# A change to a kernel

A Trainium2 kernel in Tile for eight cores. Each change is traced through the code before it is run; then its result is given, and at the end why.

## The inputs

From the reference program:

~~~python
kernel_name = 'mk_conv_attn_hybrid_d2_conv_nhwc768_r4_7e7bc7'
~~~

The reference program's inputs, by name, type and shape, before any split over the cores:

~~~text
x: bfloat16 [8, 32, 32, 192]
L0_conv_qkv_w: bfloat16 [192, 576]
L0_conv_qkv_b: bfloat16 [576]
L0_conv_proj_w: bfloat16 [192, 192]
L0_conv_proj_b: bfloat16 [192]
L0_conv_rel_pos_h: bfloat16 [63, 16]
L0_conv_rel_pos_w: bfloat16 [63, 16]
L1_attn_Wq: bfloat16 [192, 192]
L1_attn_bq: bfloat16 [192]
L1_attn_Wk: bfloat16 [192, 192]
L1_attn_bk: bfloat16 [192]
L1_attn_Wv: bfloat16 [192, 192]
L1_attn_bv: bfloat16 [192]
L1_ffn_W1: bfloat16 [16, 192, 192]
L1_ffn_b1: bfloat16 [16, 192]
L1_ffn_W2: bfloat16 [16, 192, 192]
L1_ffn_b2: bfloat16 [16, 192]
L1_ffn_Wg: bfloat16 [16, 192]
L1_ffn_bg: bfloat16 [16]
~~~

## The kernel

This version passes the check below. Parts that the changes do not touch are left out, as marked.

~~~python
import ml_dtypes
import numpy as np
from contextlib import ExitStack
import concourse.bass as bass
from concourse import mybir
from concourse.kernels.custom_comms.mesh import tile_mesh_allgather_device
BF = mybir.dt.bfloat16
F32 = mybir.dt.float32
U32 = mybir.dt.uint32
ACTF = mybir.ActivationFunctionType
OP = mybir.AluOpType
def input_shard_spec():
    return {"x": (("core_a", "core_b", "hbm"), None, None, None)}
def consts_np():
# ... lines 15 to 17 left out
    for kt in range(8):
        for q in range(128):
            m = (q % 4) * 4 + kt % 4
            for j in range(4):
                oha[32 * j + 16 + m, kt, q] = 1.0
    c["oha"] = oha.reshape(128, 1024)
    ohb = np.zeros((128, 128))
    for q in range(128):
# ... lines 26 to 36 stand in the diff
            for hf in range(2):
                for m in range(16):
                    qw, kw = 8 * cc + tt, 4 * hf + m % 4 + 8 * (m // 4)
                    ea[qw - kw + 31, tt, cc, hf, m] = 1.0
    c["ea"] = ea.reshape(63, 1024)
    eb = np.zeros((63, 32, 32))
    for qh in range(32):
# ... lines 44 to 58 stand in the diff
    cnp, gmat = consts_np()
    x = ins["x"]
    out = outs[0]
    with ExitStack() as es:
# ... lines 63 to 72 stand in the diff
        def m32(name="m"):
            return mp.tile([128, 512], F32, tag="m", name=name)
        def m16(name="mb"):
            return mp.tile([128, 1024], BF, tag="m", name=name)
        xsb = sb("xsb", [128, 8, 192])
        xv = x[0].rearrange("h w c -> (h w) c").rearrange("(p t) c -> p t c", p=128)
        def const(name, shape):
            arr = cnp[name].astype(ml_dtypes.bfloat16)
            d = nc.inline_tensor(arr, name="c_" + name)
            t = cp.tile(shape, BF, name="k_" + name)
            return d, t
        ident_d, ident = const("ident", [128, 128])
        SY.dma_start(out=ident[:], in_=ident_d[:])
        SY.dma_start(out=xsb[:, 0:4, :], in_=xv[:, 0:4, :])
        S.dma_start(out=xsb[:, 4:8, :], in_=xv[:, 4:8, :])
# ... lines 88 to 91 left out
        S.dma_start(out=relw[:, :, 0:16], in_=ins["L0_conv_rel_pos_w"][:, :].unsqueeze(1).to_broadcast([63, 4, 16]))
        S.dma_start(out=relh[:, :, 0:16], in_=ins["L0_conv_rel_pos_h"][:, :].unsqueeze(1).to_broadcast([63, 4, 16]))
# ... lines 94 to 97 left out
        w1A = sb("w1A", [128, 576])
        w1B = sb("w1B", [65, 576])
        SY.dma_start(out=w1A[:], in_=ins["L0_conv_qkv_w"][0:128, :])
        SY.dma_start(out=w1B[0:64, :], in_=ins["L0_conv_qkv_w"][128:192, :])
        SY.dma_start(out=w1B[64:65, :], in_=ins["L0_conv_qkv_b"][:].unsqueeze(0))
        gm_d = nc.inline_tensor(gmat.astype(np.float32), name="c_gm")
        gmA = cp.tile([128, 192], F32, name="gmA")
# ... lines 105 to 112 stand in the diff
        SY.dma_start(out=ohb[:], in_=ohb_d[:])
        eps5 = cp.tile([128, 1], F32, name="eps5")
        V.memset(eps5[:], 1e-5)
        wtmp = cp.tile([128, 1], F32, name="wtmp")
        S.preload_act_table_set("natural_log_exp_and_others")
        S.activation(wtmp[:], eps5[:], ACTF.Exp)
        ZZ = sb("ZZ", [128, 12288], tag="Z")
# ... lines 120 to 124 left out
            pa = sb(name + "pA", [128, 3, 4, 32])
            pb = sb(name + "pB", [65, 3, 4, 32])
# ... lines 127 to 132 left out
        xnA = sb("xnA", [128, 1024])
        xnB = sb("xnB", [65, 1024])
        G.memset(xnB[64:65, :], 1.0)
        mhalf = cp.tile([128, 8], F32, name="mhalf")
        G.memset(mhalf[:], -0.5)
        wq = pad_alloc("wq")
        wk_ = pad_alloc("wk")
# ... lines 140 to 147 stand in the diff
        Va2 = sb("Va2", [128, 8, 12, 32])
        G.memset(Va2[:], 1.0)
        ones1 = cp.tile([1, 128], BF, name="ones1")
        G.memset(ones1[:], 1.0)
        xTA = m16("xTA")
        xTB = m16("xTB")
        for tt in range(8):
            T.transpose(xTA[:, tt * 128:(tt + 1) * 128], xsb[:, tt, 0:128], ident[:])
        for tt in range(8):
            T.transpose(xTB[0:64, tt * 128:(tt + 1) * 128], xsb[:, tt, 128:192], ident[:])
        stA = wk.tile([128, 2, 6], F32, tag="gst", name="gstA")
        stB = wk.tile([128, 2, 6], F32, tag="gst", name="gstB")
        gs = wk.tile([128, 4], F32, tag="gs", name="gs")
        for h in range(2):
            V.bn_stats(stA[:, h, :], xTA[:, h * 512:h * 512 + 512])
        mvA = wk.tile([128, 2], F32, tag="gmv", name="mvA")
        V.bn_aggr(mvA[:], stA[:])
        junk = sb("junk", [64, 1024], tag="res")
        S.activation(junk[:], xTB[0:64, :], ACTF.Copy, accum_out=gs[0:64, 2:3])
        S.activation(junk[:], xTB[0:64, :], ACTF.Square, accum_out=gs[0:64, 3:4])
        V.tensor_copy(gs[:, 0:1], mvA[:, 0:1])
        V.scalar_tensor_tensor(gs[:, 1:2], mvA[:, 0:1], mvA[:, 0:1], mvA[:, 1:2], OP.mult, OP.add)
        V.tensor_scalar(gs[0:64, 2:4], gs[0:64, 2:4], 1.0 / 1024, None, OP.mult)
        gps = up.tile([128, 512], F32, tag="u", name="gps")
        T.matmul(gps[:, 0:2], lhsT=gmA[:, 0:128], rhs=gs[:, 0:2], start=True, stop=False)
        T.matmul(gps[:, 0:2], lhsT=gmB[:, 0:128], rhs=gs[0:64, 2:4], start=False, stop=True)
        gpb = scp.tile([128, 1024], F32, tag="sc2", name="gpb")
        T.matmul(gpb[0:64, 0:2], lhsT=gmA[:, 128:192], rhs=gs[:, 0:2], start=True, stop=False)
        T.matmul(gpb[0:64, 0:2], lhsT=gmB[:, 128:192], rhs=gs[0:64, 2:4], start=False, stop=True)
        def norm_coef(n, ps, nm):
            g = wk.tile([128, 2], F32, tag="ngg", name="ngg" + nm)
            V.tensor_copy(g[0:n, :], ps)
            var = wk.tile([128, 1], F32, tag="ngv", name="ngv" + nm)
            V.scalar_tensor_tensor(var[0:n, :], g[0:n, 0:1], g[0:n, 0:1], g[0:n, 1:2], OP.mult, OP.subtract)
            lv = wk.tile([128, 1], F32, tag="ngl", name="ngl" + nm)
            S.activation(lv[0:n, :], var[0:n, :], ACTF.Ln, scale=-1.0, bias=eps5[0:n, :])
            rs = wk.tile([128, 1], F32, tag="ngr", name="ngr" + nm)
            S.activation(rs[0:n, :], lv[0:n, :], ACTF.Exp, scale=-0.5)
            nb = wk.tile([128, 1], F32, tag="ngb", name="ngb" + nm)
            V.scalar_tensor_tensor(nb[0:n, :], g[0:n, 0:1], -1.0, rs[0:n, :], OP.mult, OP.mult)
            return rs, nb
        rsA, nbA = norm_coef(128, gps[:, 0:2], "A")
        rsB, nbB = norm_coef(64, gpb[0:64, 0:2], "B")
        for h in range(2):
            c = slice(h * 512, h * 512 + 512)
            V.tensor_scalar(xnA[:, c], xTA[:, c], rsA[:], nbA[:], OP.mult, OP.add)
# ... lines 194 to 200 stand in the diff
                T.matmul(mz[:, h * 512:h * 512 + 512], lhsT=relw[:].rearrange("p a b -> p (a b)"), rhs=ea[:, h * 512:h * 512 + 512], start=True, stop=True)
            za = ZA.rearrange("p a b c d e -> p (a b c) d e")
            for j in range(4):
                r = slice(32 * j, 32 * j + 32)
                S.copy(ZB[r, :, j, :], mh[r, 0:1024].rearrange("p (a m) -> p a m", m=32))
            for h in range(2):
                for j in range(4):
                    r = slice(32 * j, 32 * j + 32)
                    eng = S.copy if (h == 0 and j % 2 == 0) else V.tensor_copy
                    eng(za[r, h * 32:h * 32 + 32, j, 16:32], mz[r, h * 512:h * 512 + 512].rearrange("p (a m) -> p a m", m=16))
# ... lines 211 to 217 stand in the diff
            T.matmul(dst_ps, lhsT=w[1][:, g].rearrange("p j c -> p (j c)"), rhs=sB_[:, c], start=False, stop=True)
        def k1(g, blk):
            ps = m32("k1ps")
            proj_T(ps[:], wk_, g, xnA, xnB, blk)
            c = slice(blk * 512, blk * 512 + 512)
            V.tensor_tensor(Ka[:, g, c], ps[:], oha[:, c], OP.add)
        def q1_parts(g, blk, first=False):
            st = {}
            c = slice(blk * 512, blk * 512 + 512)
            ev = S.copy if first else V.tensor_copy
            def p0():
                ps = m32("q1ps")
                proj_T(ps[:], wq, g, xnA, xnB, blk)
                st["q"] = wk.tile([128, 512], BF, tag="qT", name="qT")
                ev(st["q"][:], ps[:])
# ... lines 233 to 246 stand in the diff
                for qh in range(32):
                    rq = qT[:].rearrange("p (t q) -> p t q", t=4)[:, :, 4 * qh:4 * qh + 4]
                    ro = rb[:].rearrange("p (t q) -> p t q", t=4)[:, :, 4 * qh:4 * qh + 4]
                    T.matmul(ro, lhsT=ZB[:, qh].rearrange("p j m -> p (j m)"), rhs=rq, start=True, stop=True)
                ev(RW[:, g, c], rb[:])
            return [p0, pb, lambda: pa(0), lambda: pa(1)]
        def vproj(dst, sA_, sB_, wvA, wvB, t0):
            ps = m32("vps")
            for u in range(2):
                c = slice((t0 + u) * 128, (t0 + u) * 128 + 128)
                o = ps[:, u * 192:u * 192 + 192]
                T.matmul(o, lhsT=sA_[:, c], rhs=wvA, start=True, stop=False)
                T.matmul(o, lhsT=sB_[:, c], rhs=wvB, start=False, stop=True)
            V.tensor_copy(dst[:, t0:t0 + 2, :, 0:16], ps[:, 0:384].rearrange("p (t h c) -> p t h c", t=2, h=12))
        U_all = {}
        class Stream:
# ... lines 263 to 270 stand in the diff
                    w = self.size
                    self.cur = scp.tile([128, w * 512], F32, tag="sc%d" % w, name="sct")
                    self.pt = pp.tile([128, w * 512], BF, tag="P%d" % w, name="P")
                    self.units = []
                b = len(self.units)
                self.units.append((u, self.cur[:, b * 512:b * 512 + 512], self.pt[:, b * 512:b * 512 + 512]))
                if len(self.units) == self.size:
                    self.flush()
            def flush(self):
# ... lines 280 to 314 stand in the diff
        bgd = Background()
        rcall = sb("rcall", [128, 192], F32)
        def norm_o(g, n, U, O, rc):
            nt = n // 128
            ub = wk.tile([128, 512], BF, tag="ub", name="ub")
            V.tensor_copy(ub[:, 0:n], U[:, 0:n])
            tp = m16("utp")
            for tl in range(nt):
                T.transpose(tp[:, tl * 128:(tl + 1) * 128], ub[:, tl * 128:(tl + 1) * 128], ident[:])
            tv = tp[:, 0:n].rearrange("p (t j c) -> p t j c", t=nt, j=4)
            r4 = rc.rearrange("p (t j o) -> p t j o", t=nt, j=4)
            V.reciprocal(r4, tv[:, :, :, 16:17])
            V.tensor_tensor(O[:, 0:nt, g * 64:(g + 1) * 64].rearrange("p t (j c) -> p t j c", j=4),
# ... lines 328 to 348 stand in the diff
            n = len(tts)
            mv = wk.tile([128, 4, 2], F32, tag="lmv", name="lmv")
            for i, tt in enumerate(tts):
                st = wk.tile([128, 6], F32, tag="lst", name="lst")
                V.bn_stats(st[:], t[:, tt, :])
                V.bn_aggr(mv[:, i, :], st[:])
            ve = wk.tile([128, 4], F32, tag="lve", name="lve")
            V.tensor_scalar(ve[:, 0:n], mv[:, 0:n, 1], 1e-5, None, OP.add)
            rs = wk.tile([128, 4], F32, tag="lrs", name="lrs")
            G.tensor_tensor(rs[:, 0:n], ve[:, 0:n], mhalf[:, 0:n], OP.pow)
            nb = wk.tile([128, 4], F32, tag="lnb", name="lnb")
            V.scalar_tensor_tensor(nb[:, 0:n], mv[:, 0:n, 0], -1.0, rs[:, 0:n], OP.mult, OP.mult)
            for i, tt in enumerate(tts):
                V.tensor_scalar(dst(i), t[:, tt, :], rs[:, i:i + 1], nb[:, i:i + 1], OP.mult, OP.add)
        def to_T(src, dA, dB, co):
            tp = m16("ttp")
# ... lines 365 to 371 left out
        W = {}
        tn = {}
        def post1_parts(blk, O):
            st = {}
            def proj(tp):
                ps = m32("pjp")
                for u in range(2):
                    tl = tp * 2 + u
                    c = slice(tl * 128, tl * 128 + 128)
                    o = ps[:, u * 192:u * 192 + 192]
                    T.matmul(o, lhsT=oTA[:, c], rhs=W["pw"][0][:], start=True, stop=False)
                    T.matmul(o, lhsT=oTB[:, c], rhs=W["pw"][1][:], start=False, stop=True)
                t0 = blk * 4 + tp * 2
                V.tensor_tensor(t1[:, t0:t0 + 2, :].rearrange("p a b -> p (a b)"), ps[:, 0:384],
                                xsb[:, t0:t0 + 2, :].rearrange("p a b -> p (a b)"), OP.add)
            def ln():
                st["tn"] = wk.tile([128, 4, 192], BF, tag="tn", name="tn")
                layernorm(t1, [blk * 4 + i for i in range(4)], lambda i: st["tn"][:, i, :])
            def alloc():
                if blk == 0:
                    tn["A"] = sb("tnA", [128, 1024], tag="xnA")
                    tn["B"] = sb("tnB", [65, 1024], tag="xnB")
                    G.memset(tn["B"][64:65, :], 1.0)
                to_T(lambda tl: st["tn"][:, tl, :], tn["A"], tn["B"], blk * 512)
            return [lambda: to_T(lambda tl: O[:, tl, :], oTA, oTB, 0), lambda: proj(0), lambda: proj(1), ln, alloc]
        Q2, K2 = {}, {}
        def qk2_parts(blk):
            def al():
                Q2[blk] = sb("Q2_%d" % blk, [128, 3, 512], tag="Q0%d" % blk)
                K2[blk] = sb("K2_%d" % blk, [128, 3, 512], tag="Q1%d" % blk)
            def one(g, which):
                if not (blk in Q2):
                    al()
                w, d = (W["k2"], K2) if which == "k" else (W["q2"], Q2)
                ps = m32("qk2")
                proj_T(ps[:], w, g, tn["A"], tn["B"], blk)
                V.tensor_copy(d[blk][:, g, :], ps[:])
            r = []
            for g in range(3):
                r.append(lambda g=g: one(g, "k"))
                r.append(lambda g=g: one(g, "q"))
                if g == 0:
                    for tp in range(2):
                        r.append(lambda tp=tp: vproj(Va2, tn["A"], tn["B"], W["v2"][0][:], W["v2"][1][:], blk * 4 + tp * 2))
            return r
        blocks1 = {0: (0, 512), 1: (512, 512)}
        def scores1(units):
            for pas in range(2):
                for (u, o, _) in units:
                    g, j, kts, blk = u
                    kt = kts[0]
# ... lines 423 to 427 left out
        O1 = {b: wk.tile([128, 4, 192], BF, tag="O", name="O1_%d" % b) for b in range(2)}
# ... lines 429 to 431 left out
        for f in q1_parts(0, 0, True):
            f()
        def wload(name, wap, bap):
            a = sb(name + "A", [128, 192])
            b = sb(name + "B", [65, 192])
            SY.dma_start(out=a[:], in_=wap[0:128, :])
            SY.dma_start(out=b[0:64, :], in_=wap[128:192, :])
# ... lines 439 to 448 stand in the diff
            W["q2s"] = wload("q2", ins["L1_attn_Wq"], ins["L1_attn_bq"])
            W["k2s"] = wload("k2", ins["L1_attn_Wk"], ins["L1_attn_bk"])
            W["v2"] = wload("v2", ins["L1_attn_Wv"], ins["L1_attn_bv"])
            W["wg"] = sb("wgs", [16, 192])
            SY.dma_start(out=W["wg"][:], in_=ins["L1_ffn_Wg"][:, :])
            W["1s"] = load_w("L1_ffn_W1")
            for n in ("b1", "b2"):
                W[n] = sb(n + "s", [16, 192])
                SY.dma_start(out=W[n][:], in_=ins["L1_ffn_" + n][:, :])
            W["bg"] = sb("bgs", [1, 16])
            SY.dma_start(out=W["bg"][:], in_=ins["L1_ffn_bg"][:].unsqueeze(0))
            io_d = nc.inline_tensor(np.tile(np.arange(16, dtype=np.float32), (128, 1)), name="c_iota")
            W["iota"] = cp.tile([128, 16], F32, name="iota16")
            SY.dma_start(out=W["iota"][:], in_=io_d[:])
            W["q2"] = pad_alloc("wq2")
            W["k2"] = pad_alloc("wk2")
            pad_fill(W["q2"], W["q2s"][0], W["q2s"][1], 0)
            pad_fill(W["k2"], W["k2s"][0], W["k2s"][1], 0)
# ... lines 467 to 483 stand in the diff
            ps = m16("wgp")
            T.transpose(ps[:, 0:16], W["wg"][:, 0:128], ident[0:16, 0:16])
            T.transpose(ps[:, 16:32], W["wg"][:, 64:192], ident[0:16, 0:16])
            V.tensor_copy(wgA[:], ps[:, 0:16])
# ... lines 488 to 506 stand in the diff
        bgd.flush()
# ... lines 508 to 514 stand in the diff
                    g, j, kts, blk = u
                    off, n = blocks2[blk]
                    if i >= len(kts):
                        continue
                    kt = kts[i]
                    r = slice(32 * j, 32 * j + 32)
                    k4 = (kt % 4) * 128
                    T.matmul(o[:, i * n:(i + 1) * n], lhsT=K2[kt // 4][r, g, k4:k4 + 128],
                             rhs=Q2[off // 512][r, g, off % 512:off % 512 + n], start=True, stop=True)
        O2 = {b: sb("O2_%d" % b, [128, n // 128, 192]) for b, (_, n) in blocks2.items()}
        s2 = Stream(scores2, float(1.0 / np.sqrt(192.0)), make_av(Va2, blocks2, O2, 96))
        s2.hook = bgd.tick
        res = sb("res", [128, 8, 192], tag="res")
# ... lines 528 to 641 stand in the diff
            tile_mesh_allgather_device(tc, every[:, :, c], res[:, t0:t1_, :].rearrange("p t c -> p (t c)"), "R p f -> S p R f",
                                       replica_groups=GROUP)
            SY.dma_start(out=ov[:, :, c], in_=every[:, :, c])
        def merge(*ls):
            r = []
            n = max(len(l) for l in ls)
# ... lines 648 to 650 left out
                        r.append(l[i])
            return r
        def banks(blk, g, kts):
            off, n = blocks2[blk]
            m = 512 // n
            for k0 in range(0, len(kts), m):
# ... lines 657 to 703 stand in the diff
~~~

## The check

Each version is built for the chip and then run in the instruction-level simulator with its race detector on. The run must end, and the outputs must be finite and agree with the reference within bounds. A version can fail by a data race, a semaphore race, a deadlock, NaN or inf, wrong values, a read of memory that it has not written, or a refusal by the build. The simulator fills memory that was never written with NaN and refuses most reads of bytes that still belong to an earlier tile. Tile gives a tile its slot at its first write; tiles of one tag take their slots in the order in which the code first writes them, while other ready work may be reordered; a deadlock over slots is found when the kernel is built.

## Change 1, to the kernel above

~~~diff
--- before.py
+++ after.py
@@ -26,11 +26,6 @@
         for j in range(4):
             ohb[32 * j + q // 4, q] = 1.0
     c["ohb"] = ohb
-    idq = np.zeros((128, 128))
-    for j in range(4):
-        for d in range(16):
-            idq[32 * j + d, 32 * j + d] = 0.25
-    c["idq"] = idq
     ea = np.zeros((63, 8, 4, 2, 16))
     for tt in range(8):
         for cc in range(4):
@@ -44,15 +39,15 @@
         for kh in range(32):
             eb[qh - kh + 31, qh, kh] = 1.0
     c["eb"] = eb.reshape(63, 1024)
-    sel = np.zeros((16, 24, 128))
-    for i in range(24):
-        for q in range(128):
-            sel[(i * 128 + q) // 192, i, q] = 1.0
-    c["sel"] = sel.reshape(16, 24 * 128)
+    sel = np.zeros((16, 16, 128))
+    for e in range(16):
+        sel[e, e, :] = 1.0
+    c["sel"] = sel.reshape(16, 16 * 128)
     ch = np.arange(192)
     gm = (ch[:, None] // 6 == ch[None, :] // 6) / 6.0
     return c, gm
 GROUP = [list(range(8))]
+PRIO = 120
 def kernel(tc, ins, outs):
     nc = tc.nc
     V, S, G, T, SY = nc.vector, nc.scalar, nc.gpsimd, nc.tensor, nc.sync
@@ -63,10 +58,10 @@
         cp = es.enter_context(tc.sbuf_pool(name="const", bufs=1))
         big = es.enter_context(tc.sbuf_pool(name="big", bufs=1))
         wk = es.enter_context(tc.sbuf_pool(name="work", bufs=2))
-        pp = es.enter_context(tc.sbuf_pool(name="pp", bufs=10))
+        pp = es.enter_context(tc.sbuf_pool(name="pp", bufs=5))
         scp = es.enter_context(tc.psum_pool(name="scp", bufs=1))
         up = es.enter_context(tc.psum_pool(name="up", bufs=1))
-        mp = es.enter_context(tc.psum_pool(name="mp", bufs=2))
+        mp = es.enter_context(tc.psum_pool(name="mp", bufs=1))
         dp = es.enter_context(tc.tile_pool(name="dp", bufs=1, space=bass.MemoryType.DRAM))
         def sb(name, shape, dt=BF, tag=None):
             return big.tile(shape, dt, name=name, tag=tag or name)
@@ -105,8 +100,6 @@
         gmB = cp.tile([64, 192], F32, name="gmB")
         SY.dma_start(out=gmA[:], in_=gm_d[0:128, :])
         SY.dma_start(out=gmB[:], in_=gm_d[128:192, :])
-        idq_d, idq = const("idq", [128, 128])
-        SY.dma_start(out=idq[:], in_=idq_d[:])
         oha_d, oha = const("oha", [128, 1024])
         SY.dma_start(out=oha[:], in_=oha_d[:])
         ohb_d, ohb = const("ohb", [128, 128])
@@ -140,8 +133,10 @@
         pad_fill(wk_, w1A, w1B, 192)
         pad_fill(wq, w1A, w1B, 0)
         G.memset(ZZ[:, 4096:8192].bitcast(U32), 0)
-        Va1 = sb("Va1", [128, 8, 12, 32])
-        G.memset(Va1[:], 1.0)
+        KV = sb("KV", [128, 6144], tag="X1")
+        Va1 = KV[:, 0:3072].rearrange("p (a b c) -> p a b c", a=8, b=12)
+        Ka = KV[:, 3072:6144].rearrange("p (a b) -> p a b", a=3)
+        G.memset(Va1, 1.0)
         oTA = sb("oTA", [128, 512])
         oTB = sb("oTB", [65, 512])
         G.memset(oTB[64:65, :], 1.0)
@@ -194,7 +189,7 @@
             S.activation(xnB[0:64, c], xTB[0:64, c], ACTF.Identity, scale=rsB[0:64, :], bias=nbB[0:64, :])
         def fill_rel():
             mz = scp.tile([128, 1024], F32, tag="sc2", name="mz")
-            mh = scp.tile([128, 1536], F32, tag="sc3", name="mh")
+            mh = scp.tile([128, 2048], F32, tag="sc4", name="mh")
             for h in range(2):
                 T.matmul(mh[:, h * 512:h * 512 + 512], lhsT=relh[:].rearrange("p a b -> p (a b)"), rhs=eb[:, h * 512:h * 512 + 512], start=True, stop=True)
             for h in range(2):
@@ -211,7 +206,6 @@
         fill_rel()
         Qa = [[sb("Qa%d%d" % (a, b), [128, 3, 512], tag="Q%d%d" % (a, b)) for b in range(2)] for a in range(2)]
         RW = sb("RW", [128, 3, 1024])
-        Ka = sb("Ka", [128, 3, 1024])
         def proj_T(dst_ps, w, g, sA_, sB_, blk):
             c = slice(blk * 512, blk * 512 + 512)
             T.matmul(dst_ps, lhsT=w[0][:, g].rearrange("p j c -> p (j c)"), rhs=sA_[:, c], start=True, stop=False)
@@ -233,14 +227,13 @@
             def pa(a):
                 qT = st["q"]
                 ra = m32("ra")
-                T.matmul(ra[:], lhsT=idq[:], rhs=qT[:], start=True, stop=False)
                 for tl in range(4):
                     for cc in range(4):
                         lw = ZA[:, blk * 4 + tl, cc, a].rearrange("p j m -> p (j m)")
                         rq = qT[:, tl * 128:(tl + 1) * 128].rearrange("p (h c) -> p c h", c=4)[:, cc, :]
                         ro = ra[:, tl * 128:(tl + 1) * 128].rearrange("p (h c) -> p c h", c=4)[:, cc, :]
-                        T.matmul(ro, lhsT=lw, rhs=rq, start=False, stop=(tl == 3 and cc == 3))
-                V.tensor_copy(Qa[a][blk][:, g, :], ra[:])
+                        T.matmul(ro, lhsT=lw, rhs=rq, start=True, stop=True)
+                V.scalar_tensor_tensor(Qa[a][blk][:, g, :], qT[:], 0.25, ra[:], OP.mult, OP.add)
             def pb():
                 qT = st["q"]
                 rb = m32("rb")
@@ -263,8 +256,9 @@
             def __init__(self, scores, scale, av):
                 self.scores, self.scale, self.av = scores, scale, av
                 self.cur = None
-                self.size = 3
+                self.size = 4
                 self.hist = []
+                self.ready = []
                 self.hook = None
             def bank(self, u):
                 if self.cur is None:
@@ -280,35 +274,39 @@
                 if self.cur is None:
                     return
                 w = len(self.units) * 512
-                with tc.high_priority(offset=400):
+                with tc.high_priority(offset=PRIO):
                     self.scores(self.units)
                     S.activation(self.pt[:, 0:w], self.cur[:, 0:w], ACTF.Exp, scale=self.scale)
                 self.hist.append(self.units)
                 self.cur = None
-                self.size = 5 - self.size
-                while len(self.hist) > 2:
-                    self.av(self.hist.pop(0))
+                self.size = 6 - self.size
+                self.emit_av(1)
                 if self.hook:
                     self.hook()
+            def emit_av(self, keep):
+                while len(self.hist) > keep:
+                    self.ready += self.hist.pop(0)
+                while len(self.ready) >= 4 or (keep == 0 and self.ready):
+                    self.av(self.ready[:4])
+                    self.ready = self.ready[4:]
             def drain(self):
                 self.flush()
-                while self.hist:
-                    self.av(self.hist.pop(0))
+                self.emit_av(0)
         class Background:
             def __init__(self):
                 self.q = []
                 self.credit = 0.0
                 self.rate = 0.0
             def add(self, fns, n):
-                self.flush()
-                self.q = list(fns)
+                self.q += list(fns)
                 self.rate = len(self.q) / float(max(n, 1))
-                self.credit = 0.0
             def tick(self):
                 self.credit += self.rate
                 while self.q and self.credit >= 1.0:
                     self.q.pop(0)()
                     self.credit -= 1.0
+                if not self.q:
+                    self.credit = 0.0
             def flush(self):
                 while self.q:
                     self.q.pop(0)()
@@ -328,21 +326,24 @@
                             tv[:, :, :, 0:16], r4.to_broadcast([128, nt, 4, 16]), OP.mult)
         def make_av(Va, blocks, Os, rc0):
             def av(units):
-                for (u, _, p) in units:
-                    g, j, kts, blk = u
-                    off, n = blocks[blk]
-                    key = (blk, g)
-                    if key not in U_all:
-                        U_all[key] = [up.tile([128, 512], F32, tag="u", name="U"), 0]
-                    ent = U_all[key]
-                    for i, kt in enumerate(kts):
+                for i in range(max(len(u[0][2]) for u in units)):
+                    for (u, _, p) in units:
+                        g, j, kts, blk = u
+                        off, n = blocks[blk]
+                        key = (blk, g)
+                        if i >= len(kts):
+                            continue
+                        if key not in U_all:
+                            U_all[key] = [up.tile([128, 512], F32, tag="u", name="U"), 0]
+                        ent = U_all[key]
+                        kt = kts[i]
                         T.matmul(ent[0][32 * j:32 * j + 32, 0:n], lhsT=Va[:, kt, 4 * g + j, :], rhs=p[:, i * n:(i + 1) * n],
                                  start=(kt == 0), stop=(kt == 7))
                         ent[1] += 1
-                    if ent[1] == 32:
-                        c = rc0 + (off // 128) * 12 + g * 4 * (n // 128)
-                        norm_o(g, n, ent[0], Os[blk], rcall[:, c:c + 4 * (n // 128)])
-                        del U_all[key]
+                        if ent[1] == 32:
+                            c = rc0 + (off // 128) * 12 + g * 4 * (n // 128)
+                            norm_o(g, n, ent[0], Os[blk], rcall[:, c:c + 4 * (n // 128)])
+                            del U_all[key]
             return av
         t1 = sb("t1", [128, 8, 192], F32)
         def layernorm(t, tts, dst):
@@ -439,10 +440,11 @@
             SY.dma_start(out=b[64:65, :], in_=bap[:].unsqueeze(0))
             return a, b
         def load_w(n):
-            a = sb(n + "sA", [128, 16, 192], tag="WsA")
-            b = sb(n + "sB", [64, 16, 192], tag="WsB")
-            SY.dma_start(out=a[:], in_=ins[n][:, 0:128, :].rearrange("e h d -> h e d"))
-            SY.dma_start(out=b[:], in_=ins[n][:, 128:192, :].rearrange("e h d -> h e d"))
+            ab = sb(n + "s", [128, 24, 192], tag="X2")
+            a, b = ab[:, 0:16, :], ab[:, 16:24, :]
+            SY.dma_start(out=a, in_=ins[n][:, 0:128, :].rearrange("e h d -> h e d"))
+            for hf in range(2):
+                SY.dma_start(out=b[64 * hf:64 * hf + 64, :, :], in_=ins[n][8 * hf:8 * hf + 8, 128:192, :].rearrange("e h d -> h e d"))
             return a, b
         def loads2():
             W["pw"] = wload("pw", ins["L0_conv_proj_w"], ins["L0_conv_proj_b"])
@@ -467,17 +469,25 @@
         loads2()
         W1p = sb("W1p", [128, 24, 192])
         W2p = sb("W2p", [128, 24, 192])
-        def wtrans(key, dst, i0):
-            if key not in W:
-                W[key] = load_w("L1_ffn_W2")
-            ps = m16("wtp")
-            fa = W[key][0][:].rearrange("p e d -> p (e d)")
-            fb = W[key][1][:].rearrange("p e d -> p (e d)")
-            for u in range(4):
-                i = i0 + u
-                T.transpose(ps[:, u * 192:u * 192 + 128], fa[:, i * 128:(i + 1) * 128], ident[:])
-                T.transpose(ps[:, u * 192 + 128:u * 192 + 192], fb[:, i * 128:(i + 1) * 128], ident[0:64, 0:64])
-            V.tensor_copy(dst[:, i0:i0 + 4, :].rearrange("p a b -> p (a b)"), ps[:, 0:768])
+        def wt_parts(key, name, dst):
+            def get():
+                if key not in W:
+                    W[key] = load_w(name)
+                return W[key]
+            def pA(i0):
+                ps = m16("wtp")
+                fa = get()[0].rearrange("p e d -> p (e d)")
+                for u in range(4):
+                    T.transpose(ps[:, u * 128:u * 128 + 128], fa[:, (i0 + u) * 128:(i0 + u + 1) * 128], ident[:])
+                V.tensor_copy(dst[:, i0:i0 + 4, 0:128], ps[:, 0:512].rearrange("p (a b) -> p a b", a=4))
+            def pB(i0):
+                ps = m16("wtp")
+                fb = get()[1].rearrange("p e d -> p (e d)")
+                for u in range(4):
+                    T.transpose(ps[:, u * 128:u * 128 + 128], fb[:, (i0 + u) * 128:(i0 + u + 1) * 128], ident[:])
+                V.tensor_copy(dst[:].rearrange("p (hf i) c -> p i hf c", hf=2)[:, i0:i0 + 4, :, 128:192],
+                              ps[:, 0:512].rearrange("p (i hf c) -> p i hf c", i=4, hf=2))
+            return [lambda i0=i0: pA(i0) for i0 in range(0, 24, 4)] + [lambda i0=i0: pB(i0) for i0 in range(0, 12, 4)]
         wgA = sb("wgA", [128, 16])
         wgB = sb("wgB", [128, 16])
         def wg_trans():
@@ -488,19 +498,19 @@
             V.tensor_copy(wgB[:], ps[:, 16:32])
         wvA, wvB = w1A[:, 384:576], w1B[:, 384:576]
         vp = [lambda t0=t0: vproj(Va1, xnA, xnB, wvA, wvB, t0) for t0 in (0, 2, 4, 6)]
-        wt1 = [lambda i0=i0: wtrans("1s", W1p, i0) for i0 in range(0, 24, 4)]
-        wt2 = [lambda i0=i0: wtrans("2s", W2p, i0) for i0 in range(0, 24, 4)]
+        wt1 = wt_parts("1s", "L1_ffn_W1", W1p)
+        wt2 = wt_parts("2s", "L1_ffn_W2", W2p)
         prep = {
             (0, 0): vp[0:1] + [lambda: k1(0, 1)] + vp[1:] + [lambda: k1(1, 0)] + q1_parts(1, 0) + [lambda: k1(1, 1)],
-            (0, 1): [lambda: k1(2, 0)] + q1_parts(2, 0) + [lambda: k1(2, 1)] + wt1[0:3],
-            (0, 2): q1_parts(0, 1) + wt1[3:] + [wg_trans],
+            (0, 1): [lambda: k1(2, 0)] + q1_parts(2, 0) + [lambda: k1(2, 1)],
+            (0, 2): q1_parts(0, 1) + [wg_trans],
             (1, 0): q1_parts(1, 1) + post1_parts(0, O1[0]),
             (1, 1): q1_parts(2, 1) + qk2_parts(0),
-            (1, 2): wt2,
+            (1, 2): [],
         }
         for blk in range(2):
             for g in range(3):
-                bgd.add(prep[(blk, g)], 11)
+                bgd.add(prep[(blk, g)], 9)
                 for kt in range(8):
                     for j in range(4):
                         s1.bank((g, j, [kt], blk))
@@ -508,7 +518,7 @@
         s1.drain()
         for f in post1_parts(1, O1[1]) + qk2_parts(1):
             f()
-        blocks2 = {0: (0, 512), 1: (512, 256), 2: (768, 128), 3: (896, 128)}
+        blocks2 = {0: (0, 256), 1: (256, 256), 2: (512, 256), 3: (768, 128), 4: (896, 128)}
         def scores2(units):
             for i in range(max(len(u[0][2]) for u in units)):
                 for (u, o, _) in units:
@@ -528,114 +538,110 @@
         every = sb("every", [128, 8, 1536], tag="Z")
         hpre = sb("hpre", [128, 8, 192])
         hx = sb("hx", [128, 8, 256], tag="hx")
-        W["sel"] = sb("sel", [16, 24, 128], tag="RW")
+        W["sel"] = sb("sel", [16, 16, 128], tag="RW")
         sel_d = nc.inline_tensor(cnp["sel"].astype(ml_dtypes.bfloat16), name="c_sel")
         SY.dma_start(out=W["sel"][:].rearrange("a b c -> a (b c)"), in_=sel_d[:])
-        mcount = [0]
-        maskTs = {}
-        mdram = {}
-        def trans3(src, ev):
-            tp = m16("t3")
-            for s, c0 in enumerate((0, 128, 64)):
-                T.transpose(tp[:, s * 128:(s + 1) * 128], src[:, c0:c0 + 128], ident[:])
-            Sx = wk.tile([128, 3, 128], BF, tag="Sx", name="Sx")
-            ev(Sx[:].rearrange("p a b -> p (a b)"), tp[:, 0:384])
-            return Sx
-        def mask_dma(tt):
-            mcount[0] += 1
-            M = sb("M", [128, 8, 3, 128], tag=("Ka", "Va1")[mcount[0] % 2])
-            d = mdram[tt]
-            ts = d.tensor if hasattr(d, "tensor") else d
-            SY.dma_start(out=M[:, :, 0, :], in_=bass.AP(ts, d.offset, [[0, 128], [256, 8], [1, 128]]))
-            SY.dma_start(out=M[:, :, 2, :], in_=bass.AP(ts, d.offset + 128, [[0, 128], [256, 8], [1, 128]]))
-            for hh in range(2):
-                SY.dma_start(out=M[64 * hh:64 * hh + 64, :, 1, :], in_=bass.AP(ts, d.offset + 128 * hh, [[0, 64], [256, 8], [1, 128]]))
-            return M
-        def mult_M(Sx, M, tg):
-            mT = sb("mT", [128, 24, 128], tag=tg)
-            V.tensor_tensor(mT[:].rearrange("p (m s) t -> p m (s t)", m=8),
-                            Sx[:].rearrange("p s t -> p (s t)").unsqueeze(1).to_broadcast([128, 8, 384]),
-                            M[:].rearrange("p m s t -> p m (s t)"), OP.mult)
-            return mT
-        def mult_pe(Sx, maskT, tg):
-            mT = sb("mT", [128, 24, 128], tag=tg)
-            for m in range(8):
-                ps = m32("mb")
-                for s in range(3):
-                    T.matmul(ps[:, s * 128:(s + 1) * 128], lhsT=W["sel"][:, 3 * m + s, :], rhs=maskT[0:16, :], start=True, stop=True)
-                V.tensor_tensor(mT[:, 3 * m:3 * m + 3, :], ps[:, 0:384].rearrange("p (s t) -> p s t", s=3), Sx[:], OP.mult)
-            return mT
-        def moe(mT, Wp, maskT, bs):
-            ps = m32("moe")
-            for i in range(24):
-                T.matmul(ps[:, 0:192], lhsT=mT[:, i, :], rhs=Wp[:, i, :], start=(i == 0), stop=False)
-            T.matmul(ps[:, 0:192], lhsT=maskT[0:16, :], rhs=bs[:], start=False, stop=True)
-            return ps
-        def ffnA_parts(tt, blk, last=False):
-            off, n = blocks2[blk]
+        def ffn(b, last=False):
+            off, n = blocks2[b]
+            nt = n // 128
+            t0 = off // 128
+            tts = list(range(t0, t0 + nt))
             st = {}
+            def trans3(src, ev):
+                tp = m16("t3")
+                for i in range(nt):
+                    for s, c0 in enumerate((0, 128, 64)):
+                        T.transpose(tp[:, s * n + i * 128:s * n + (i + 1) * 128], src(i)[:, c0:c0 + 128], ident[:])
+                Sx = wk.tile([128, 3, 256], BF, tag="Sx", name="Sx")
+                ev(Sx[:, :, 0:n], tp[:, 0:3 * n].rearrange("p (s t) -> p s t", s=3))
+                return Sx
+            def mask_mult(tg):
+                Sx, M = st["S"], st["M"]
+                mT = sb("mT", [128, 8, 3, 256], tag=tg)
+                Mv = M[:, :, 0:n].rearrange("p (m two) t -> p m two t", two=2)
+                def mul(eng, r, s, par):
+                    k = r.stop - r.start
+                    eng.tensor_tensor(mT[r, :, s, 0:n], Sx[r, s, 0:n].unsqueeze(1).to_broadcast([k, 8, n]), Mv[r, :, par, :], OP.mult)
+                mul(G, slice(0, 64), 1, 0)
+                mul(G, slice(64, 128), 1, 1)
+                mul(V, slice(0, 128), 0, 0)
+                mul(V, slice(0, 128), 2, 1)
+                st["mT"] = mT
+            def moe(i, Wp, bs):
+                ps = m32("moe")
+                mT = st["mT"]
+                for k in range(24):
+                    T.matmul(ps[:, 0:192], lhsT=mT[:, k // 3, k % 3, i * 128:(i + 1) * 128], rhs=Wp[:, k, :], start=(k == 0), stop=False)
+                T.matmul(ps[:, 0:192], lhsT=st["maskT"][:, i * 128:(i + 1) * 128], rhs=bs[:], start=False, stop=True)
+                return ps
+            def load_M():
+                M = wk.tile([128, 16, 256], BF, tag="M", name="M", bufs=2)
+                d = st["md"]
+                ts = d.tensor if hasattr(d, "tensor") else d
+                SY.dma_start(out=M[:, :, 0:n], in_=bass.AP(ts, d.offset, [[0, 128], [n, 16], [1, n]]))
+                st["M"] = M
             def a0():
-                tl = tt - off // 128
-                V.tensor_tensor(t1[:, tt, :], t1[:, tt, :], O2[blk][:, tl, :], OP.add)
-                tx = wk.tile([128, 256], BF, tag="tnx", name="tnx")
-                layernorm(t1, [tt], lambda i: tx[:, 0:192])
-                V.tensor_copy(tx[:, 192:256], tx[:, 0:64])
-                st["S"] = trans3(tx, V.tensor_copy)
+                V.tensor_tensor(t1[:, t0:t0 + nt, :], t1[:, t0:t0 + nt, :], O2[b][:], OP.add)
+                tx = wk.tile([128, 2, 256], BF, tag="tnx", name="tnx")
+                layernorm(t1, tts, lambda i: tx[:, i, 0:192])
+                V.tensor_copy(tx[:, 0:nt, 192:256], tx[:, 0:nt, 0:64])
+                st["S"] = trans3(lambda i: tx[:, i, :], V.tensor_copy)
             def a1():
                 Sx = st["S"]
                 lp = m32("lg")
-                T.matmul(lp[:, 0:16], lhsT=Sx[:, 0, :], rhs=wgA[:], start=True, stop=False)
-                T.matmul(lp[:, 0:16], lhsT=Sx[64:128, 2, :], rhs=wgB[64:128, :], start=False, stop=False)
-                T.matmul(lp[:, 0:16], lhsT=ones1[:], rhs=W["bg"][:], start=False, stop=True)
-                lg = wk.tile([128, 16], F32, tag="lgs", name="lgs")
-                V.tensor_copy(lg[:], lp[:, 0:16])
-                mx = wk.tile([128, 8], F32, tag="mx", name="mx")
-                ix = wk.tile([128, 8], U32, tag="ix", name="ix")
-                V.max_with_indices(mx[:], ix[:], lg[:])
-                xf = wk.tile([128, 1], F32, tag="xf", name="xf")
-                V.tensor_copy(xf[:], ix[:, 0:1])
-                mk = wk.tile([128, 16], BF, tag="mk", name="mk")
-                V.tensor_scalar(mk[:], W["iota"][:], xf[:], None, OP.is_equal)
+                for i in range(nt):
+                    c = slice(i * 128, i * 128 + 128)
+                    o = lp[:, i * 16:i * 16 + 16]
+                    T.matmul(o, lhsT=Sx[:, 0, c], rhs=wgA[:], start=True, stop=False)
+                    T.matmul(o, lhsT=Sx[64:128, 2, c], rhs=wgB[64:128, :], start=False, stop=False)
+                    T.matmul(o, lhsT=ones1[:], rhs=W["bg"][:], start=False, stop=True)
+                lg = wk.tile([128, 2, 16], F32, tag="lgs", name="lgs")
+                V.tensor_copy(lg[:, 0:nt, :].rearrange("p a b -> p (a b)"), lp[:, 0:16 * nt])
+                mk = wk.tile([128, 2, 16], BF, tag="mk", name="mk")
+                for i in range(nt):
+                    mx = wk.tile([128, 8], F32, tag="mx", name="mx")
+                    ix = wk.tile([128, 8], U32, tag="ix", name="ix")
+                    V.max_with_indices(mx[:], ix[:], lg[:, i, :])
+                    xf = wk.tile([128, 1], F32, tag="xf", name="xf")
+                    V.tensor_copy(xf[:], ix[:, 0:1])
+                    V.tensor_scalar(mk[:, i, :], W["iota"][:], xf[:], None, OP.is_equal)
                 mtp = m16("mtp")
-                T.transpose(mtp[0:16, 0:128], mk[:], ident[:])
-                maskT = wk.tile([16, 128], BF, tag="maskT%d" % tt, name="maskT", bufs=1)
-                V.tensor_copy(maskT[:], mtp[0:16, 0:128])
-                maskTs[tt] = maskT
-                if not last:
-                    d = dp.tile([16, 128], BF, tag="md%d" % tt, name="md%d" % tt)
-                    SY.dma_start(out=d[:], in_=maskT[:])
-                    mdram[tt] = d[:]
-                    st["M"] = mask_dma(tt)
-            def a2():
+                for i in range(nt):
+                    T.transpose(mtp[0:16, i * 128:(i + 1) * 128], mk[:, i, :], ident[:])
+                maskT = wk.tile([16, 256], BF, tag="maskT%d" % b, name="maskT", bufs=1)
+                V.tensor_copy(maskT[:, 0:n], mtp[0:16, 0:n])
+                st["maskT"] = maskT
                 if last:
-                    st["mT"] = mult_pe(st["S"], maskTs[tt], "WsA")
+                    mb = scp.tile([128, 2048], F32, tag="sc4", name="mb")
+                    for e in range(16):
+                        T.matmul(mb[:, e * 128:(e + 1) * 128], lhsT=W["sel"][:, e, :], rhs=maskT[:, 0:128], start=True, stop=True)
+                    M = wk.tile([128, 16, 256], BF, tag="M", name="M", bufs=2)
+                    for h in range(2):
+                        S.copy(M[:, h * 8:h * 8 + 8, 0:128], mb[:, h * 1024:h * 1024 + 1024].rearrange("p (e t) -> p e t", e=8))
+                    st["M"] = M
                 else:
-                    st["mT"] = mult_M(st["S"], st["M"], "WsA")
-            def a3():
-                hp = moe(st["mT"], W1p, maskTs[tt], W["b1"])
+                    d = dp.tile([16, n], BF, tag="md%d" % b, name="md%d" % b)
+                    SY.dma_start(out=d[:], in_=maskT[:, 0:n])
+                    st["md"] = d[:]
+                    load_M()
+            def a3(i):
+                hp = moe(i, W1p, W["b1"])
                 if last:
-                    S.activation(hx[:, tt, 0:192], hp[:, 0:192], ACTF.Gelu)
+                    S.activation(hx[:, t0 + i, 0:192], hp[:, 0:192], ACTF.Gelu)
                 else:
-                    V.tensor_copy(hpre[:, tt, :], hp[:, 0:192])
-            return [a0, a1, a2, a3]
+                    V.tensor_copy(hpre[:, t0 + i, :], hp[:, 0:192])
+            def b0():
+                G.tensor_copy(hx[:, t0:t0 + nt, 192:256], hx[:, t0:t0 + nt, 0:64])
+                st["S"] = trans3(lambda i: hx[:, t0 + i, :], V.tensor_copy)
+            def b2(i):
+                yp = moe(i, W2p, W["b2"])
+                V.tensor_tensor(res[:, t0 + i, :], yp[:, 0:192], t1[:, t0 + i, :], OP.add)
+            A = [a0, a1]
+            B = [lambda: mask_mult("X1")] + [lambda i=i: a3(i) for i in range(nt)]
+            C = [b0, lambda: mask_mult("X2")] + [lambda i=i: b2(i) for i in range(nt)]
+            return A, B, C, (load_M if not last else (lambda: None))
         def gelu(t0, t1_):
             S.activation(hx[:, t0:t1_, 0:192], hpre[:, t0:t1_, :], ACTF.Gelu)
-        def ffnB_parts(tt, last=False):
-            st = {}
-            def b0():
-                G.tensor_copy(hx[:, tt, 192:256], hx[:, tt, 0:64])
-                st["S"] = trans3(hx[:, tt, :], V.tensor_copy)
-                if not last:
-                    st["M"] = mask_dma(tt)
-            def b1():
-                if last:
-                    st["mT"] = mult_pe(st["S"], maskTs[tt], "WsB")
-                else:
-                    st["mT"] = mult_M(st["S"], st["M"], "WsB")
-            def b2():
-                yp = moe(st["mT"], W2p, maskTs[tt], W["b2"])
-                V.tensor_tensor(res[:, tt, :], yp[:, 0:192], t1[:, tt, :], OP.add)
-            return [b0, b1, b2]
         ov = out[:, :, :, :].rearrange("r h w c -> r (h w c)").rearrange("r (p f) -> p r f", p=128)
         def gather(t0, t1_):
             c = slice(t0 * 192, t1_ * 192)
@@ -657,47 +663,33 @@
                 for j in range(4):
                     s2.bank((g, j, kts[k0:k0 + m], blk))
         lo, hi = [0, 1, 2, 3], [4, 5, 6, 7]
+        nop = lambda: None
+        F = {b: ffn(b, b == 4) for b in range(5)}
+        bgd.add(wt1 + wt2, 16)
         banks(0, 0, lo)
-        banks(0, 1, lo)
         banks(0, 0, hi)
-        banks(0, 1, hi)
+        banks(0, 1, lo + hi)
         banks(0, 2, lo + hi)
-        f0 = []
-        for tt in range(4):
-            f0 += ffnA_parts(tt, 0)
-        f0 += [lambda: gelu(0, 4)]
-        for tt in range(4):
-            f0 += ffnB_parts(tt)
-        f0 += [lambda: gather(0, 4)]
-        banks(1, 0, lo)
-        bgd.add(f0, 22)
-        banks(1, 0, hi)
-        banks(1, 1, lo + hi)
-        banks(1, 2, lo + hi)
-        f1 = []
-        for tt in (4, 5):
-            f1 += ffnA_parts(tt, 1)
-        f1 += [lambda: gelu(4, 6)]
-        for tt in (4, 5):
-            f1 += ffnB_parts(tt)
-        f1 += [lambda: gather(4, 6)]
-        banks(2, 0, lo + hi)
-        bgd.flush()
-        bgd.add(f1, 14)
-        banks(2, 1, lo + hi)
+        bgd.add(F[0][0] + [nop] * 3 + F[0][1], 14)
+        for g in range(3):
+            banks(1, g, lo + hi)
+        bgd.add(F[1][0] + [nop] * 3 + F[1][1] + [lambda: gelu(0, 4), F[0][3]], 10)
+        for g in range(2):
+            banks(2, g, lo + hi)
+        bgd.add(F[0][2] + [F[1][3]] + F[1][2] + [lambda: gather(0, 4)], 6)
         banks(2, 2, lo + hi)
-        banks(3, 0, lo + hi)
-        banks(3, 1, lo + hi)
-        banks(3, 2, lo + hi)
+        bgd.add(F[2][0] + [nop] * 3 + F[2][1], 8)
+        for g in range(3):
+            banks(3, g, lo + hi)
+        bgd.add(F[3][0] + [nop] * 3 + [lambda: gelu(4, 6), F[2][3]] + F[3][1] + F[2][2] + [lambda: gather(4, 6)], 8)
+        for g in range(3):
+            banks(4, g, lo + hi)
         s2.drain()
         bgd.flush()
-        for f in ffnA_parts(6, 2):
-            f()
-        for f in ffnA_parts(7, 3, True):
+        for f in F[4][0]:
             f()
         gelu(6, 7)
-        for f in ffnB_parts(7, True):
-            f()
-        for f in ffnB_parts(6):
+        F[3][3]()
+        for f in F[4][1] + F[3][2] + F[4][2]:
             f()
         gather(6, 8)
~~~

### Trace

1. The hunks in order.
   - consts: drops `idq`, and reshapes `sel` from 24 to 16 selectors.
   - `PRIO = 120` replaces the offset 400 in `flush`.
   - Pools: `pp` 10 to 5, `mp` 2 to 1.
   - The `idq` load goes.
   - `KV` (tag X1) now holds `Va1` and `Ka` as views; the separate `Ka` goes.
   - `mh` becomes `[128, 2048]` F32 on tag sc4 in place of sc3.
   - `pa` drops the identity matmul and adds 0.25·q on VectorE.
   - `Stream` alternates sizes 4 and 2, with `emit_av` and `ready`.
   - `Background` appends rather than flushing.
   - `av` is interleaved by `i`.
   - `load_w` uses one tile of tag X2.
   - `wtrans` becomes `wt_parts`.
   - Blocks of the second attention become five; `ffn(b)` replaces `ffnA_parts` and `ffnB_parts`; the tail is rescheduled.

2. PSUM sum. sc2 is `w * 512` fp32 with w=2, 4096 bytes, so 2 banks. sc4 is 8192 bytes, 4 banks. `up` tag u has 1 bank. `mp` tag m at bufs=1 has 1 bank: `m32` is 512·4 = 2048 bytes and `m16` is 1024·2 = 2048 bytes. The total is 2+4+1+1 = 8, and the Trainium skill's PSUM page gives 8 banks of 2 KiB per partition. Before, it was 2+3+1+2 = 8. It fits exactly, so the second m slot paid for the wider score tile.

3. `Stream` sizes: `self.size = 6 - self.size` gives 4, 2, 4, 2. Tags are P4/sc4 and P2/sc2, matching `mz` on sc2 and `mh` on sc4. No sc3 remains in the printed lines.

4. Which code holds two m tiles at once? With one slot, the first write of each m tile must wait for the release of the previous one, after that tile's last access. The first users in code order are
   `xTA = m16("xTA")` and `xTB = m16("xTB")`.
   Both carry `tag="m"` and no `bufs` of their own. Eight transposes fill `xTA`, 128 columns each; then eight fill `xTB[0:64]`. The first `xTB` transpose is the second tile's first write, so it needs the slot that `xTA` holds.

5. When does `xTA` end? Its readers are `V.bn_stats(stA[:, h, :], xTA[:, h * 512:h * 512 + 512])` for h = 0, 1, and later `V.tensor_scalar(xnA[:, c], xTA[:, c], rsA[:], nbA[:], OP.mult, OP.add)` for h = 0, 1. The second pair is the last access printed. Could it run without `xTB`?
   - `rsA` comes from `norm_coef(128, gps[:, 0:2], "A")`, which begins with `V.tensor_copy(g[0:n, :], ps)` from `gps`.
   - `gps[:, 0:2]` is finished by `T.matmul(gps[:, 0:2], lhsT=gmB[:, 0:128], rhs=gs[0:64, 2:4], start=False, stop=True)`.
   - `gs[0:64, 2:4]` is written by `S.activation(junk[:], xTB[0:64, :], ACTF.Copy, accum_out=gs[0:64, 2:3])` and by the Square activation into column 3, then scaled by 1/1024.
   - Both activations read `xTB[0:64, :]`, written by the transposes of step 4.
   So `xTB` transpose 0 waits for the `xTA` release; that waits for `xnA`; that waits for `rsA`, `gps`, `gs[0:64, 2:4]`, and hence `xTB`. The chain is a closed cycle.

6. Can reordering break it? Every edge is either a read after a write or the slot reuse. Priorities pick among ready work, and none of this becomes ready. Could `xTB` take the slot first? Tiles of one tag are first written in code order, so `xTA` goes first. Even reversed, the `xnB` activation reads `xTB` with `rsB`, which comes from `gpb` and needs `gs[:, 0:2]`, from `mvA`, from `xTA`; the cycle would be the same. With bufs=2 the two tiles had a slot each, which is why the passing kernel did not meet this. No hunk touches the group-norm front lines to copy `xTA` out early.

7. Is anything refused earlier, while the code is traced? The new views are checked for shape.
   - `KV` is `[128, 6144]`: `Va1` takes 8·12·32 = 3072 and `Ka` takes 3·1024 = 3072. Good.
   - `wt_parts.pA` writes 4·128 = 512 bf16 columns and copies them to `dst[:, i0:i0 + 4, 0:128]`, i0 up to 20.
   - `pB`: `b` has 8·192 = 1536 = 12·128 columns and i0 is 0, 4, 8; the destination `"p (hf i) c -> p i hf c"` with hf=2 gives `[128, 4, 2, 64]`, and the source `(i hf c)` gives 4·2·64 = 512. They agree.
   - `trans3` at n=256 fills 768 of 1024 columns.
   - In `mask_mult` every operand is `[k, 8, n]`, and GpSimd sees only SBUF tiles.
   - `V.scalar_tensor_tensor(Qa[a][blk][:, g, :], qT[:], 0.25, ra[:], OP.mult, OP.add)` has one PSUM input, the single one VectorE may take.
   - `mb` is 16·128 = 2048 fp32, each matmul within one bank.
   Nothing here is refused.

8. SBUF. `pp` falls from 10·(3072+2048) = 51200 to 5·(4096+2048) = 30720 bytes, a saving of 20480. `M` adds 2·8192 = 16384, while X1 and X2 at 12288 replace `Va1`+`Ka` (12288) and `WsA`+`WsB` (12288). The full total cannot be formed from the printed lines, but the direction does not suggest overflow.

9. Value checks, in brief. `pa` now starts each strided matmul with `start=True` in one bank; these do not accumulate, so clearing bits is harmless, and the 16 outputs tile the 512 columns. The 0.25 scale replaces the `idq` diagonal, which covered only d < 16 of each 32; the remaining rows of `qT` depend on the padding in the omitted `pad_alloc` and `pad_fill` lines, so they are not judged here. `sel[e, e, :]` broadcasts mask row e to all partitions, as `M` needs.

10. The `W[key]` lookup: `wt1` uses "1s", loaded in `loads2`; "2s" is loaded at its first `get()`, on tag X2, after the `wt1` reads in queue order. The `mask_mult("X2")` tiles come after the `wt2` reads, and `mask_mult("X1")` comes after first-attention use of `KV`. No second cycle is evident there. For a later m holder, `ra` is consumed before the next m tile in `q1_parts`, and `tp` in `norm_o` is read by its own reciprocal and multiply. The double hold is confined to `xTA`/`xTB`.

11. Weighing. The cycle between `xTA` and `xTB` over the single m slot sits at the front of the kernel, does not depend on the schedule, and no printed line opens it. Slot cycles are found at the build. The forecast is a deadlock, met before any run.

Verdict before the run: it deadlocks (chance of passing: 3 in 100).

### Result

The version deadlocked.

~~~text
concourse.bass_interp.DeadlockException: Deadlock detected!
Tile every_1849 (needed by I-3126, InstRemoteDMABroadcastHostgenTriggerAnt from custom_comms/mesh.py::135) is waiting for a slot of tag 'Z' of pool 'big' (bufs=1); all of that tag's slots are held by ZZ_149.
Tile xTB_180 (needed by I-189, InstMatmult from kernel.py::152) is waiting for a slot of tag 'm' of pool 'mp' (bufs=1); all of that tag's slots are held by xTA_179.
Tile mz_240 (needed by I-244, InstMatmult from kernel.py::196) is waiting for a slot of tag 'sc2' of pool 'scp' (bufs=1); all of that tag's slots are held by gpb_213.
Tile tnB_1315 (needed by I-1316, InstMemset from kernel.py::395) is waiting for a slot of tag 'xnB' of pool 'big' (bufs=1); all of that tag's slots are held by xnB_153.
Tile L1_ffn_W2s_2049 (needed by I-2050, InstDMACopy from kernel.py::445) is waiting for a slot of tag 'X2' of pool 'big' (bufs=1); all of that tag's slots are held by L1_ffn_W1s_368.
If the tiles on a line above must be live at the same time, raise bufs= for their tag or give some of them another tag.
Core 0, ins I-190, InstMatmult from kernel.py::152 deadlocked waiting for instruction I-189, InstMatmult from kernel.py::152 to start in instruction I-190
Core 0, ins I-191, InstMatmult from kernel.py::152 deadlocked waiting for instruction I-190, InstMatmult from kernel.py::152 to start in instruction I-191
Core 0, ins I-193, InstMatmult from kernel.py::152 deadlocked waiting for instruction I-189, InstMatmult from kernels/tile_own_3
~~~

## Trying a fix

Step 5 found it: I-189 is the first xTB_180 transpose, refused tag m, held by xTA_179. Give xTB the idle sc4. The same slip: blk 0's ttp would hold m awaiting xnA, which later q1_parts(2, 1) reads through m; move those parts ahead of post1_parts.

~~~diff
--- before.py
+++ after.py
@@ -146,5 +146,5 @@
         G.memset(ones1[:], 1.0)
         xTA = m16("xTA")
-        xTB = m16("xTB")
+        xTB = scp.tile([128, 1024], BF, tag="sc4", name="xTB")
         for tt in range(8):
             T.transpose(xTA[:, tt * 128:(tt + 1) * 128], xsb[:, tt, 0:128], ident[:])
@@ -505,6 +505,6 @@
             (0, 1): [lambda: k1(2, 0)] + q1_parts(2, 0) + [lambda: k1(2, 1)],
             (0, 2): q1_parts(0, 1) + [wg_trans],
-            (1, 0): q1_parts(1, 1) + post1_parts(0, O1[0]),
-            (1, 1): q1_parts(2, 1) + qk2_parts(0),
+            (1, 0): q1_parts(1, 1) + q1_parts(2, 1) + post1_parts(0, O1[0]),
+            (1, 1): qk2_parts(0),
             (1, 2): [],
         }
~~~

PSUM stays at 8 banks: xTB fits inside sc4 and ends before mh needs it. The queue for (1, 0) grows to 13 parts; O1[0] is complete before its ninth, and all xnA readers now precede tnA. Gather, mask and weight queues look ordered. Left-out lines, the unsummed SBUF total and the values of the padded rows of qT remain the risk. Chance of passing: 77 in 100.

The patched version passed the check.

The run confirms that the patched version builds and passes, so space and the padded rows of `qT` hold; it was not run on a chip. The patch cures the `xTB` fault and keeps one m slot. `mh` must now wait for the last read of `xTB`, an overlap given up. The reorder of `prep` was never run alone and its cause guesses at left-out `to_T` lines, so a cycle there is likely, not proven.

## Why change 1 failed

The deciding rule is the stated slot rule: a tag has as many slots as `bufs`, and a slot is kept until its tile's last access. Before the change, `bufs=2` in the `mp` pool gave `xTA` and `xTB` a slot each.

A likely second cycle follows the same rule through two tags. A tile that holds the only m slot must not wait, for its evacuation, on a slot whose holder is still to be read by later work that needs m. The second slot likely protected `to_T` in `post1_parts(0, O1[0])` as well, where `q1_parts(2, 1)` came after it. `to_T`'s body is partly left out, and no run isolates this. The message's other lines are likely consequences of the first stop, though the `tnB` line fits the second cycle too.

On a chip. The build stops while the instructions are being ordered, so no program exists and nothing reaches a chip.

The trace in hindsight. The forecast was right, and for the real cause; step 5 traced the full cycle.

Step 10 is likely false: "The double hold is confined to `xTA`/`xTB`". `alloc` calls `to_T`, which takes `tp = m16("ttp")` and fills `tnA`, on tag xnA; `q1_parts(2, 1)`, queued later in the failing version, still reads `xnA` and needs an m tile. That rests on left-out `to_T` lines.

The recounted numbers agree: 2+4+1+1 = 8 banks, 20480 bytes saved in `pp`, 16384 for `M`. The failing run settled the deadlock. The patched version passed with the lines of steps 8 and 9 unchanged, which settles the space and the values that those steps left open.

To carry over. When a change cuts a tag's `bufs` from 2 to 1, list each pair of that tag's tiles whose lives overlap, and ask whether the first one's last reader needs the second, or needs work queued after the second that takes the same tag. Ask too whether the first one's evacuation waits for a slot of another tag whose holder such later work still reads.
